# A change to a kernel

A Trainium2 kernel in raw Bass. Each change is traced through the code before it is run; then its result is given, and at the end why.

## The inputs

From the reference program:

~~~python
kernel_name = 'mk_xattn_seq_d1_seqx_r8_f6de38'
~~~

The reference program's inputs, by name, type and shape:

~~~text
x: float32 [32, 56, 512]
ctx_4096: float32 [32, 1500, 512]
mask_BxS2_ik0: int32 [32, 1500]
L0_xattn_Wq: float32 [512, 512]
L0_xattn_bq: float32 [512]
L0_xattn_Wk: float32 [512, 512]
L0_xattn_bk: float32 [512]
L0_xattn_Wv: float32 [512, 512]
L0_xattn_bv: float32 [512]
L0_xattn_Wo: float32 [512, 512]
L0_xattn_bo: float32 [512]
L0_xattn_ln_g: float32 [512]
L0_xattn_ln_b: float32 [512]
~~~

## The kernel

This version passes the check below. Parts that the changes do not touch are left out, as marked.

~~~python
from contextlib import ExitStack
import concourse.bass as bass
from concourse import mybir
F32 = mybir.dt.float32
F32R = mybir.dt.float32r
I32 = mybir.dt.int32
ALU = mybir.AluOpType
ACT = mybir.ActivationFunctionType
AX = mybir.AxisListType
P = 128
B, L, S, D = 32, 56, 1500, 512
NH, HD = 32, 16
KT = D // P
NG = 4
HG = NH // NG
SC = 125
NC_ = S // SC
NP = 6
SP_ = S // NP
NQ = 3
SQ = S // NQ
CQ = NC_ // NQ
NR = 3
NV = 3
DH = D // 2
HW = HG * L
HALF = HW // 2
VW = HD + 1
NQB = 4
BPB = B // NQB
ROWS = B * L
NT = ROWS // P
EPS = 1e-5
MASKED = -3.0e38
FLOOR = -1.0e38
MQ = HW // 4
def build_program(nc, ctxT, maskT, xT, x_rows, wqT, wkT, wvT, woT, bq, bk, bv_col, bo, ln_g,
                  ln_b, ident_in, head_mask_in, den_sel_in, q_scratch, att_scratch, out):
    with ExitStack() as ctx:
        def sb(name, shape, dt=F32):
            return ctx.enter_context(nc.sbuf_tensor(name + "_sb", shape, dt))
        def psum(name, shape):
            return ctx.enter_context(nc.psum_tensor(name, shape, F32))
        def sem(name):
            return ctx.enter_context(nc.semaphore(name))
        s_buf = sb("s_buf", [P, 2, NC_, HW])
        k_a = sb("k_a", [P, S], F32R)
        k_b = sb("k_b", [P, S], F32R)
        v_sb = sb("v_sb", [P, NC_, NH, VW])
        qd_hi = sb("qd_hi", [P, 2, 2, HALF], F32R)
        qd_lo = sb("qd_lo", [P, 2, 2, HALF], F32R)
        q_raw = sb("q_raw", [P, NG, 2, L])
        q_hi = sb("q_hi", [P, NG, 2, L], F32R)
        q_lo = sb("q_lo", [P, NG, 2, L])
        mx = sb("mx", [P, 2, HW])
        mx_one = sb("mx_one", [P, HW])
        col_max = sb("col_max", [MQ, 4])
        diag_hi = sb("diag_hi", [MQ, 4, MQ], F32R)
        diag_lo = sb("diag_lo", [MQ, 4, MQ], F32R)
        col_hi = sb("col_hi", [MQ, 4], F32R)
        col_lo = sb("col_lo", [MQ, 4])
        mask_i = sb("mask_i", [P, NC_], I32)
        mask_bias = sb("mask_bias", [P, NC_])
        o_raw = sb("o_raw", [P, 2 * L])
        o_rec = sb("o_rec", [P, 2 * L])
# ... lines 66 to 69 left out
        head_mask = sb("head_mask", [P, 4])
# ... lines 71 to 73 left out
        bk_sb = sb("bk_sb", [P, KT])
        bv_sb = sb("bv_sb", [P, NG, 2])
        with ExitStack() as projections:
            def sb_proj(name, shape, dt=F32):
                return projections.enter_context(nc.sbuf_tensor(name + "_sb", shape, dt))
# ... lines 79 to 85 left out
        wo_out = sb("wo_out", [P, KT, D])
        bo_out = sb("bo_out", [P, D])
        assert 4 * (KT + 1) * D <= 4 * NR * KT * SP_
        att = sb("att", [P, KT, ROWS])
# ... lines 90 to 100 left out
        wv_raw = stage[:, KT * D:2 * KT * D]
        wq_raw = stage[:, 2 * KT * D:3 * KT * D].rearrange("p (k n) -> p k n", k=KT)
        NX = BPB * L
        x_at = 3 * KT * D
        x_raw = stage[:, x_at:x_at + 2 * KT * NX].rearrange("p (s k n) -> p s k n", s=2, k=KT)
        q_stage = v_sb[:, :, :, :].rearrange("p c h w -> p (c h w)")[:, 0:4 * NX].rearrange(
            "p (s n) -> p s n", s=4)
        ps_k = psum("ps_k", [P, 512])
        ps_v = psum("ps_v", [P, 512])
        ps_score = [psum(f"ps_score{i}", [P, 512]) for i in range(4)]
        ps_o = psum("ps_o", [P, 512])
        ps_max = psum("ps_max", [P, 512])
        weights_loaded = sem("weights_loaded")
        wq_loaded = sem("wq_loaded")
        consts_loaded = sem("consts_loaded")
        x_loaded = [sem(f"x_loaded{i}") for i in range(2)]
# ... lines 117 to 122 left out
        q_stored = [sem(f"q_stored{i}") for i in range(4)]
        raw_loaded = [sem(f"raw_loaded{i}") for i in range(NR)]
        batch_loaded = sem("batch_loaded")
        c_hi_ready = sem("c_hi_ready")
        c_lo_ready = sem("c_lo_ready")
        q_hi_ready = sem("q_hi_ready")
# ... lines 129 to 132 left out
        k_hi_ready = sem("k_hi_ready")
        k_lo_ready = sem("k_lo_ready")
        vproj_done = sem("vproj_done")
        v_ready = sem("v_ready")
        scores_done = sem("scores_done")
        s_ready = sem("s_ready")
# ... lines 139 to 161 left out
        y_ready = sem("y_ready")
# ... lines 163 to 168 left out
        yg_ready = sem("yg_ready")
        yo_ready = sem("yo_ready")
        out_stored = sem("out_stored")
        NMAX = 6
        SH = 4
        NSH = NC_ // SH
        QDMA = 32
        BATCH_DMA = QDMA + 16
        NT_ATT = (0, 4, NT - 1, NT)
        assert (NT - 1) * P <= (B - 1) * L
        NB = 6
        EX = 8
        block = ctx.enter_context(nc.Block())
        @block.sync
        def _(sp):
            sp.dma_start(wq_raw, wqT.rearrange("p (k n) -> p k n", k=KT)).then_inc(wq_loaded, 16)
            sp.dma_start(x_raw[:, 0], xT[0]).then_inc(x_loaded[0], 16)
            for dst, src in ((ident[:, :], ident_in), (head_mask[:, :], head_mask_in),
                             (den_sel[:, :], den_sel_in), (bq_sb[:, :], bq), (bk_sb[:, :], bk),
                             (bv_sb[:, :, :], bv_col.rearrange("p (g s) -> p g s", g=NG))):
                sp.dma_start(dst, src).then_inc(consts_loaded, 16)
            sp.dma_start(x_raw[:, 1], xT[1]).then_inc(x_loaded[1], 16)
            sp.dma_start(wk_raw, wkT).then_inc(weights_loaded, 16)
            sp.dma_start(wv_raw, wvT).then_inc(weights_loaded, 16)
            def load_piece(b, i, first):
                if not (first and i < NR):
                    sp.wait_ge(c_hi_ready, b * NP + (i + 1 - NR))
                    sp.wait_ge(c_lo_ready, b * NP + (i + 1 - NR))
                sp.dma_start(raw[:, i % NR], ctxT[bass.ds(b, 1), i].rearrange(
                    "o p k n -> (o p) k n")).then_inc(raw_loaded[i % NR], 16)
            def load_queries(b, first):
                if not first:
                    sp.wait_ge(q_lo_ready, b)
                    sp.wait_ge(mask_ready, b)
                for half in range(2):
                    sp.dma_start(q_raw[64 * half:64 * half + 64], q_scratch[bass.ds(b, 1)].rearrange(
                        "o p g s l -> (o p) g s l")).then_inc(batch_loaded, 16)
                sp.dma_start(mask_i[0:SC, :], maskT[bass.ds(b, 1)].rearrange(
                    "o p c -> (o p) c")).then_inc(batch_loaded, 16)
            def store_attention(b):
                sp.wait_ge(o_ready, (b + 1) * NG)
                for j in range(4):
                    sp.dma_start(
                        att_scratch[:, j, :, bass.ds(b, 1)].rearrange("s d o l -> d s (o l)"),
                        o_out[32 * j:32 * j + HD].rearrange("p g s l -> p (g s) l"),
                    ).then_inc(att_stored, 16)
            for i in range(NR):
                load_piece(0, i, True)
            for n in range(NQB):
                for g in range(NG):
                    i = n * NG + g
                    sp.wait_ge(q_evicted, i + 1)
                    for s in range(2):
                        sp.dma_start(
                            q_scratch[n * BPB:(n + 1) * BPB, :, g, s].rearrange("b p l -> p b l"),
                            q_stage[64 * s:64 * s + 64, i % 4].rearrange("p (b l) -> p b l", b=BPB),
                        ).then_inc(q_stored[i % 4], 16)
                if n + 2 < NQB:
                    sp.wait_ge(qproj_done, (n + 1) * NG)
                    sp.dma_start(x_raw[:, n % 2], xT[n + 2]).then_inc(x_loaded[n % 2], 16)
                if n == 0:
                    for i in range(4):
                        sp.wait_ge(q_stored[i], 32)
                    load_queries(0, True)
                if n == 2:
                    for i in range(NR, NP):
                        load_piece(0, i, True)
            for i in range(4):
                sp.wait_ge(q_stored[i], 32 * NQB)
            for i in range(NP):
                if i == NR:
                    load_queries(1, False)
                load_piece(1, i, False)
            with sp.Fori(1, B - 1) as b:
                store_attention(b - 1)
# ... lines 244 to 249 left out
            sp.wait_ge(c_lo_ready, B * NP)
            sp.dma_start(wo_out[:, :, :], woT.rearrange("p (k n) -> p k n", k=KT)).then_inc(wo_loaded, 16)
            sp.dma_start(bo_out[:, :], bo.partition_broadcast(P)).then_inc(wo_loaded, 16)
            def load_att(i):
                rows = slice(NT_ATT[i] * P, NT_ATT[i + 1] * P)
                sp.dma_start(att[:, :, rows], att_scratch.rearrange(
                    "(k s) j d b l -> (s j d) k (b l)", k=KT)[:, :, rows]).then_inc(att_loaded[i], 16)
            def load_x(i):
                tiles = slice(i * (NT // 2), (i + 1) * (NT // 2))
                sp.dma_start(y[:, tiles], x_rows.rearrange("(i p) n -> p i n", p=P)[:, tiles]).then_inc(
                    x_in[i], 16)
            sp.wait_ge(kproj_done, B * NG * NQ)
            sp.wait_ge(vproj_done, B * NG * NV)
            sp.wait_ge(att_stored, 64 * (B - 1))
# ... lines 264 to 272 left out
            def store_tiles(n, count):
                sp.wait_ge(yo_ready, n + count)
                sp.dma_start(out[bass.ds(n * P, count * P)].rearrange("(i p) n -> p i n", p=P),
                             y[:, bass.ds(n, count)]).then_inc(out_stored, 16)
            with sp.Fori(0, NT // 2 - 1) as i:
                store_tiles(i * 2, 2)
# ... lines 279 to 282 left out
        def _(pe):
            pe.wait_ge(wq_loaded, 16)
            for n in range(NQB):
                pe.wait_ge(x_loaded[n % 2], 16 * (n // 2 + 1))
                for g in range(NG):
                    i = n * NG + g
                    if i >= 4:
                        pe.wait_ge(q_evicted, i - 3)
                    for k in range(KT):
                        mm = nc.tensor.matmul(ps_score[i % 4][:, 0:NX], wq_raw[:, k, g * P:(g + 1) * P],
                                              x_raw[:, n % 2, k], start=(k == 0), stop=(k == KT - 1))
                    mm.then_inc(qproj_done, 1)
            pe.wait_ge(consts_loaded, 96)
            pe.wait_ge(memsets_done, 3)
            pe.wait_ge(weights_split_hi, 2)
            pe.wait_ge(weights_split_lo, 2)
            def project_k(t, b, g, q, first, between=None):
# ... lines 300 to 302 left out
                if not (first and g == 0 and q == 0):
                    pe.wait_ge(k_lo_ready, t * NQ + q)
                bank = ps_k[:, 0:SQ]
                keys = slice(q * SQ, (q + 1) * SQ)
                cols = slice(g * P, (g + 1) * P)
                for k in range(KT):
# ... lines 309 to 312 left out
                    mm = nc.tensor.matmul(bank, wk_lo[:, k, cols], c_hi[:, k, keys], start=False,
                                          stop=(k == KT - 1))
                mm.then_inc(kproj_done, 1)
            def project_v(t, g, n, first):
                if not (first and g == 0 and n == 0):
                    pe.wait_ge(v_ready, t * NV + n)
                half = slice((g // 2) * DH, (g // 2 + 1) * DH)
                for c in range(2):
# ... lines 321 to 323 left out
                    for k in range(KT):
                        hi, lo = c_hi[:, k, keys], c_lo[:, k, keys]
                        nc.tensor.matmul(bank, hi, wv_hi[:, k, half], start=(k == 0), stop=False)
                        nc.tensor.matmul(bank, hi, wv_lo[:, k, half], start=False, stop=False)
                        mm = nc.tensor.matmul(bank, lo, wv_hi[:, k, half], start=False,
                                              stop=(k == KT - 1))
                mm.then_inc(vproj_done, 1)
            def scores(t, g, c, first):
                if c == 0:
                    pe.wait_ge(qd_ready, t + 1)
                if c % CQ == 0:
                    pe.wait_ge(k_hi_ready, 2 * (t * NQ + c // CQ + 1))
                    pe.wait_ge(k_lo_ready, t * NQ + c // CQ + 1)
                if not (first and g == 0 and c < 4):
                    pe.wait_ge(s_ready, t * NC_ + c - 3)
                bank = ps_score[c % 4]
                for s, kk in enumerate((k_a, k_b)):
                    w = kk[:, c * SC:(c + 1) * SC]
                    o = bank[0:SC, s * HALF:(s + 1) * HALF]
                    nc.tensor.matmul(o, w, qd_hi[:, g % 2, s], start=True, stop=False)
                    mm = nc.tensor.matmul(o, w, qd_lo[:, g % 2, s], start=False, stop=True)
                mm.then_inc(scores_done, 1)
            def max_transposes(t):
                pe.wait_ge(max_step, (t + 1) * NMAX)
                if not (isinstance(t, int) and t == 0):
                    pe.wait_ge(shifted, t * NSH)
                for i in range(4):
                    mm = nc.tensor.transpose(ps_max[0:MQ, i * SC:(i + 1) * SC],
                                             mx_one[0:SC, i * MQ:(i + 1) * MQ], ident[0:SC, 0:SC])
                mm.then_inc(maxT_done, 1)
            def max_spread(t):
                pe.wait_ge(diag_ready, t + 1)
                top = ps_max[0:SC, 0:HW]
                nc.tensor.matmul(top, ones[0:MQ, 0:SC], diag_hi[:, :, :].rearrange("p a n -> p (a n)"),
                                 start=True, stop=False)
                nc.tensor.matmul(top, ones[0:MQ, 0:SC], diag_lo[:, :, :].rearrange("p a n -> p (a n)"),
                                 start=False, stop=True).then_inc(spread_done, 1)
            def times_v(t, g, c):
                if c == 0:
# ... lines 363 to 377 left out
                if c == NC_ - 1:
                    mm.then_inc(pv_done, 1)
            def denominators(t):
                pe.wait_ge(o_raw_ready, t + 1)
                nc.tensor.matmul(ps_o[:, 2 * L:4 * L], den_sel[:, :], o_raw[:, :], start=True,
                                 stop=True, skip_group_check=True).then_inc(den_done, 1)
            def step(b, g, first):
                t = b * NG + g
                begun = not (first and g == 0)
                ended = not (first and g < 2)
                project_k(t, b, g, 0, first)
                if not (first and g < 3):
                    denominators(t - 3)
                project_v(t, g, 0, first)
                project_k(t, b, g, 1, first, between=t - 1 if begun else None)
                project_v(t, g, 1, first)
                if begun:
                    max_spread(t - 1)
                project_k(t, b, g, 2, first)
                project_v(t, g, 2, first)
                for c0 in range(0, NC_, SH):
                    for c in range(c0, c0 + SH):
                        if ended:
                            times_v(t - 2, (g - 2) % NG, c)
                    for c in range(c0, c0 + SH):
                        scores(t, g, c, first)
            for g in range(NG):
                step(0, g, True)
            with pe.Fori(1, B) as b:
                for g in range(NG):
                    step(b, g, False)
            def out_tile(n, bank):
                for k in range(KT):
                    mm = nc.tensor.matmul(bank[:, :], att[:, k, n * P:(n + 1) * P], wo_out[:, k],
                                          start=(k == 0), stop=(k == KT - 1))
                mm.then_inc(out_done, 1)
            banks = [ps_k, ps_v] + ps_score
            last = B * NG - 1
            pe.wait_ge(wo_loaded, 32)
            pe.wait_ge(att_loaded[0], 16)
            pe.wait_ge(k_lo_ready, B * NG * NQ)
            out_tile(0, banks[0])
            denominators(last - 2)
            for c in range(NC_):
                times_v(last - 1, NG - 2, c)
            max_transposes(last)
            denominators(last - 1)
            pe.wait_ge(v_ready, B * NG * NV)
            out_tile(1, banks[1])
            max_spread(last)
            pe.wait_ge(s_ready, B * NG * NC_)
            out_tile(2, banks[2])
            for c in range(NC_):
# ... lines 431 to 435 left out
            out_tile(5, banks[5])
            pe.wait_ge(y_ready, 1)
            out_tile(6, banks[0])
            pe.wait_ge(y_ready, 2)
            out_tile(7, banks[1])
            for n in range(NB + 2, NT - 2):
                pe.wait_ge(y_ready, n - 1)
                out_tile(n, banks[n % 2])
            pe.wait_ge(y_ready, NT - 3)
            out_tile(NT - 2, banks[0])
            pe.wait_ge(att_loaded[2], 16)
            pe.wait_ge(y_ready, NT - 2)
            out_tile(NT - 1, banks[1])
        @block.scalar
        def _(act):
            def split_hi(b, i, first):
                act.wait_ge(raw_loaded[i % NR], (b * 2 + i // NR + 1) * 16)
                if not first:
                    act.wait_ge(kproj_done, (b * NG - 1) * NQ + i // 2 + 1)
                    if i >= NV:
                        act.wait_ge(vproj_done, (b * NG - 1) * NV + i - NV + 1)
                nc.scalar.copy(c_hi[:, :, i * SP_:(i + 1) * SP_], raw[:, i % NR]).then_inc(c_hi_ready, 1)
            act.wait_ge(consts_loaded, 96)
            nc.scalar.mul(bq_scaled[:, :], bq_sb[:, :], HD ** -0.5).then_inc(bq_ready, 1)
            act.wait_ge(bq_ready, 1)
            for i in range(NQB * NG):
                if i == 4:
                    act.wait_ge(weights_loaded, 32)
                    nc.scalar.copy(wk_hi[:, :, :].rearrange("p k n -> p (k n)"), wk_raw).then_inc(weights_split_hi, 1)
                if i == 5:
                    nc.scalar.copy(wv_hi[:, :, :].rearrange("p k n -> p (k n)"), wv_raw).then_inc(weights_split_hi, 1)
                if i >= 6 and i % 2 == 0 and i < 12:
                    split_hi(0, (i - 6) // 2, True)
                act.wait_ge(qproj_done, i + 1)
                if i >= 4:
                    act.wait_ge(q_stored[i % 4], 32 * (i // 4))
                nc.scalar.activation(q_stage[:, i % 4], ps_score[i % 4][:, 0:NX], ACT.Identity,
                                     bias=bq_scaled[:, i % NG:i % NG + 1],
                                     scale=HD ** -0.5).then_inc(q_evicted, 1)
            def round_queries(b):
                act.wait_ge(batch_loaded, (b + 1) * BATCH_DMA)
                if not (isinstance(b, int) and b == 0):
                    act.wait_ge(qd_ready, b * NG)
                nc.scalar.copy(q_hi[:, :, :, :], q_raw[:, :, :, :]).then_inc(q_hi_ready, 1)
            def evict_k_hi(t, g, q, first):
                act.wait_ge(kproj_done, t * NQ + q + 1)
                if not (first and g == 0) and q == 0:
                    act.wait_ge(scores_done, t * NC_)
                cols = slice(q * SQ, (q + 1) * SQ)
                bank = ps_k
                nc.scalar.activation(k_a[0:64, cols], bank[0:64, 0:SQ], ACT.Identity,
                                     bias=bk_sb[0:64, g:g + 1]).then_inc(k_hi_ready, 1)
                nc.scalar.activation(k_b[64:128, cols], bank[64:128, 0:SQ], ACT.Identity,
                                     bias=bk_sb[64:128, g:g + 1]).then_inc(k_hi_ready, 1)
            def exps(t, g, i):
                act.wait_ge(shifted, t * NSH + i + 1)
                part = s_buf[0:SC, g % 2, i * SH:(i + 1) * SH]
                nc.scalar.activation(part, part, ACT.Exp).then_inc(exp_done, 1)
            def evict_v(t, g, n, first):
                act.wait_ge(vproj_done, t * NV + n + 1)
                if not first and g % 2 == 0 and n == 0:
                    act.wait_ge(pv_done, t - 2)
                c = (g % 2) * 2 * NV + 2 * n
                heads = slice((g // 2) * (NH // 2), (g // 2 + 1) * (NH // 2))
                nc.scalar.copy(v_sb[0:SC, c:c + 2, heads, 0:HD], ps_v[0:SC, :].rearrange(
                    "p (c h d) -> p c h d", c=2, d=HD)).then_inc(v_ready, 1)
            def evict_scores(t, b, g, c0, c1):
                if g == 0 and c0 == 0:
                    act.wait_ge(mask_ready, b + 1)
                for c in range(c0, c1):
                    act.wait_ge(scores_done, t * NC_ + c + 1)
                    nc.scalar.activation(s_buf[0:SC, g % 2, c], ps_score[c % 4][0:SC, 0:HW],
                                         ACT.Identity, bias=mask_bias[0:SC, c:c + 1]).then_inc(s_ready, 1)
            for i in range(NR, NP):
                split_hi(0, i, True)
            round_queries(0)
            def step(b, g, first, last):
                t = b * NG + g
                begun = not (first and g == 0)
                if g == 0 and not first:
                    split_hi(b, 4, False)
                    split_hi(b, 5, False)
                evict_k_hi(t, g, 0, first)
                evict_v(t, g, 0, first)
                if g == 3 and not last:
                    round_queries(b + 1)
                    split_hi(b + 1, 0, False)
                    split_hi(b + 1, 1, False)
                evict_k_hi(t, g, 1, first)
                evict_v(t, g, 1, first)
                if g == 3 and not last:
                    split_hi(b + 1, 2, False)
                if begun:
                    exps(t - 1, (g - 1) % NG, 0)
                evict_k_hi(t, g, 2, first)
                if g == 3 and not last:
                    split_hi(b + 1, 3, False)
                if begun:
                    exps(t - 1, (g - 1) % NG, 1)
                evict_v(t, g, 2, first)
                evict_scores(t, b, g, 0, EX)
                if begun:
                    exps(t - 1, (g - 1) % NG, 2)
                evict_scores(t, b, g, EX, NC_)
            act.wait_ge(weights_split_lo, 2)
            act.wait_ge(memsets_done, 3)
            for g in range(NG):
                step(0, g, True, False)
# ... lines 544 to 550 left out
            def root(n, s):
                act.wait_ge(mv_ready, n + 1)
                nc.scalar.activation(std[:, s:s + 1], mv[:, s, 1:2], ACT.Sqrt,
                                     bias=eps[:, :]).then_inc(std_ready, 1)
            def scale(n, s):
                act.wait_ge(nmean_ready, n + 1)
                row = y[:, bass.ds(n, 1)].rearrange("p a n -> p (a n)")
                nc.scalar.activation(row, row, ACT.Identity, bias=nmean[:, s:s + 1],
                                     scale=rstd[:, s:s + 1]).then_inc(yn_ready, 1)
            act.wait_ge(eps_set, 1)
            root(0, 0)
            with act.Fori(0, NT // 2 - 1) as i:
# ... lines 563 to 570 left out
        def _(dve):
            nc.vector.memset(ps_o[:, :], 0.0).then_inc(memsets_done, 1)
            nc.vector.memset(ones[:, :].bitcast(F32), 1.0).then_inc(memsets_done, 1)
            for hi, lo, w, n in ((wk_hi, wk_lo, wk_raw, 1), (wv_hi, wv_lo, wv_raw, 2)):
                dve.wait_ge(weights_split_hi, n)
                nc.vector.tensor_tensor(lo[:, :, :].rearrange("p k n -> p (k n)"), w,
                                        hi[:, :, :].rearrange("p k n -> p (k n)").bitcast(F32),
                                        ALU.subtract).then_inc(weights_split_lo, 1)
            for i in range(4):
                dve.wait_ge(q_stored[i], 32 * NQB)
            nc.vector.memset(v_sb[:, :, :, HD:VW], 1.0).then_inc(memsets_done, 1)
            def evict_k_lo(t, g, q):
                dve.wait_ge(k_hi_ready, 2 * (t * NQ + q) + 1)
                cols = slice(q * SQ, (q + 1) * SQ)
                bank = ps_k
                nc.vector.scalar_tensor_tensor(
                    out=k_a[64:128, cols], in0=bank[0:64, 0:SQ], scalar=bk_sb[0:64, g:g + 1],
                    in1=k_a[0:64, cols].bitcast(F32), op0=ALU.add, op1=ALU.subtract)
                dve.wait_ge(k_hi_ready, 2 * (t * NQ + q) + 2)
                nc.vector.scalar_tensor_tensor(
                    out=k_b[0:64, cols], in0=bank[64:128, 0:SQ], scalar=bk_sb[64:128, g:g + 1],
                    in1=k_b[64:128, cols].bitcast(F32), op0=ALU.add, op1=ALU.subtract).then_inc(k_lo_ready, 1)
            def chunk_max(t, g, first):
                part = s_buf[0:SC, g % 2]
                acc = mx[0:SC]
                for i in range(5):
                    if i == 4 and not (first and g < 2):
                        take_output(t - 2)
                    dve.wait_ge(s_ready, t * NC_ + 2 * i + 4)
                    if i:
                        dve.wait_ge(max_step, t * NMAX + i)
                    nc.vector.tensor_tensor(acc, part[:, 2 * i + 2:2 * i + 4], acc if i else part[:, 0:2],
                                            ALU.max).then_inc(max_step, 1)
            def last_max(t):
                acc = mx[0:SC]
                if not (isinstance(t, int) and t == 0):
                    dve.wait_ge(maxT_done, t)
                dve.wait_ge(max_step, t * NMAX + 5)
                nc.vector.scalar_tensor_tensor(out=mx_one[0:SC], in0=acc[:, 0], scalar=FLOOR, in1=acc[:, 1],
                                               op0=ALU.max, op1=ALU.max).then_inc(max_step, 1)
            def mask_to_bias(b):
                dve.wait_ge(batch_loaded, (b + 1) * BATCH_DMA)
                if not (isinstance(b, int) and b == 0):
                    dve.wait_ge(s_ready, b * NG * NC_)
                nc.vector.tensor_scalar(mask_bias[0:SC, :], mask_i[0:SC, :], 0, MASKED, ALU.is_equal,
                                        ALU.mult).then_inc(mask_ready, 1)
            def partition_max(t):
                dve.wait_ge(maxT_done, t + 1)
                nc.vector.tensor_reduce(col_max[:, :], ps_max[0:MQ, 0:4 * SC].rearrange(
                    "p (a n) -> p a n", a=4), AX.X, ALU.max).then_inc(colmax_ready, 1)
                dve.wait_ge(colmax_ready, t + 1)
                nc.vector.tensor_copy(col_hi[:, :], col_max[:, :]).then_inc(colhi_ready, 1)
                for dst, src in ((diag_hi, col_hi[:, :].bitcast(F32)), (diag_lo, col_lo[:, :])):
                    if dst is diag_hi:
                        dve.wait_ge(colhi_ready, t + 1)
                        nc.vector.tensor_tensor(col_lo[:, :], col_max[:, :], src,
                                                ALU.subtract).then_inc(collo_ready, 1)
                    else:
                        dve.wait_ge(collo_ready, t + 1)
# ... lines 630 to 633 left out
            def shift(t, g):
                dve.wait_ge(spread_done, t + 1)
                top = ps_max[0:SC, 0:HW].unsqueeze(1).to_broadcast([SC, SH, HW])
                for i in range(NSH):
                    part = s_buf[0:SC, g % 2, i * SH:(i + 1) * SH]
                    nc.vector.tensor_tensor(part, part, top, ALU.subtract).then_inc(shifted, 1)
            def take_output(t):
                dve.wait_ge(pv_done, t + 1)
                if not (isinstance(t, int) and t == 0):
                    dve.wait_ge(mul_ready, t)
                nc.vector.tensor_copy(o_raw[:, :], ps_o[:, 0:2 * L]).then_inc(o_raw_ready, 1)
            def normalise(t, g, b):
                dve.wait_ge(den_done, t + 1)
                nc.vector.reciprocal(o_rec[:, :], ps_o[:, 2 * L:4 * L]).then_inc(rec_ready, 1)
                dve.wait_ge(rec_ready, t + 1)
                nc.vector.tensor_tensor(o_mul[:, :], o_raw[:, :], o_rec[:, :], ALU.mult).then_inc(mul_ready, 1)
                dve.wait_ge(mul_ready, t + 1)
                if g == 0 and not (isinstance(b, int) and b == 0):
                    dve.wait_ge(att_stored, b * 64)
                nc.vector.tensor_tensor(
                    o_out[:, g], o_mul[:, :].rearrange("p (s l) -> p s l", s=2),
                    bv_sb[:, g].unsqueeze(2).to_broadcast([P, 2, L]), ALU.add).then_inc(o_ready, 1)
            def step(b, g, first, last):
                t = b * NG + g
                begun = not (first and g == 0)
                evict_k_lo(t, g, 0)
                if begun:
                    last_max(t - 1)
                if not (first and g < 3):
                    normalise(t - 3, (g - 3) % NG, b if g == 3 else b - 1)
                if begun:
                    partition_max(t - 1)
                evict_k_lo(t, g, 1)
                if begun:
                    shift(t - 1, (g - 1) % NG)
                evict_k_lo(t, g, 2)
                chunk_max(t, g, first)
                if g == 3 and not last:
                    mask_to_bias(b + 1)
# ... lines 673 to 678 left out
            for g in range(NG):
                step(B - 1, g, False, True)
            last = B * NG - 1
            normalise(last - 2, NG - 3, B - 1)
            last_max(last)
            partition_max(last)
            take_output(last - 1)
            shift(last, NG - 1)
            normalise(last - 1, NG - 2, B - 1)
            banks = [ps_k, ps_v] + ps_score
            def tile_sum(n, s, bank):
                row = y[:, bass.ds(n, 1)].rearrange("p a n -> p (a n)")
                dve.wait_ge(out_done, n + 1)
                dve.wait_ge(xb_ready, n + 1)
                nc.vector.tensor_tensor(row, bank[:, :], row, ALU.add).then_inc(y_ready, 1)
                dve.wait_ge(wo_loaded, 32)
                dve.wait_ge(y_ready, n + 1)
                nc.vector.bn_stats(stats[:, :], row).then_inc(stats_ready, 1)
                dve.wait_ge(wo_loaded, 32)
                dve.wait_ge(stats_ready, n + 1)
                nc.vector.bn_aggr(mv[:, s], stats[:, :]).then_inc(mv_ready, 1)
            def tile_scale(n, s):
                dve.wait_ge(std_ready, n + 1)
                nc.vector.reciprocal(rstd[:, s:s + 1], std[:, s:s + 1]).then_inc(rstd_ready, 1)
                dve.wait_ge(rstd_ready, n + 1)
                nc.vector.scalar_tensor_tensor(
                    out=nmean[:, s:s + 1], in0=mv[:, s, 0:1], scalar=-1.0, in1=rstd[:, s:s + 1],
                    op0=ALU.mult, op1=ALU.mult).then_inc(nmean_ready, 1)
            def tile_gain(n):
                row = y[:, bass.ds(n, 1)].rearrange("p a n -> p (a n)")
                dve.wait_ge(yn_ready, n + 1)
                nc.vector.tensor_tensor(row, row, g_out[:, :], ALU.mult).then_inc(yg_ready, 1)
            dve.wait_ge(vproj_done, B * NG * NV)
            nc.vector.memset(eps[:, :], EPS).then_inc(eps_set, 1)
            tile_sum(0, 0, banks[0])
            tile_sum(1, 1, banks[1])
# ... lines 715 to 735 left out
        def _(pool):
            def split_lo(b, i):
                pool.wait_ge(c_hi_ready, b * NP + i + 1)
                keys = slice(i * SP_, (i + 1) * SP_)
                nc.gpsimd.tensor_tensor(c_lo[:, :, keys], raw[:, i % NR], c_hi[:, :, keys].bitcast(F32),
                                        ALU.subtract).then_inc(c_lo_ready, 1)
            def split_queries(b):
                pool.wait_ge(q_hi_ready, b + 1)
                nc.gpsimd.tensor_tensor(q_lo[:, :, :, :], q_raw[:, :, :, :], q_hi[:, :, :, :].bitcast(F32),
                                        ALU.subtract).then_inc(q_lo_ready, 1)
            def query_blocks(t, b, g, first):
                if not (first and g < 2):
                    pool.wait_ge(scores_done, (t - 1) * NC_)
                pool.wait_ge(q_lo_ready, b + 1)
                for dst, src in ((qd_hi, q_hi), (qd_lo, q_lo)):
                    for s in range(2):
                        q = src[:, g, s] if src is q_lo else src[:, g, s].bitcast(F32)
                        last = nc.gpsimd.tensor_tensor(
                            dst[:, g % 2, s].rearrange("p (h l) -> p h l", h=4),
                            q.unsqueeze(1).to_broadcast([P, 4, L]),
                            head_mask[:, :].unsqueeze(2).to_broadcast([P, 4, L]), ALU.mult)
                last.then_inc(qd_ready, 1)
            pool.wait_ge(consts_loaded, 96)
            for i in range(NP):
                split_lo(0, i)
            split_queries(0)
            query_blocks(0, 0, 0, True)
            def step(b, g, first, last):
                t = b * NG + g
                if g == 0 and not first:
                    split_lo(b, 4)
                    split_lo(b, 5)
                if g < 3:
                    query_blocks(t + 1, b, g + 1, first)
                elif not last:
                    split_queries(b + 1)
                    query_blocks(t + 1, b + 1, 0, False)
                    for i in range(4):
                        split_lo(b + 1, i)
# ... lines 775 to 781 left out
            def add_bo(i):
                pair = y[:, bass.ds(i * 2, 2)]
                nc.gpsimd.tensor_tensor(pair, pair, bo_out[:, :].unsqueeze(1).to_broadcast([P, 2, D]),
                                        ALU.add).then_inc(xb_ready, 2)
            def add_ln_b(n):
                row = y[:, bass.ds(n, 1)].rearrange("p a n -> p (a n)")
                pool.wait_ge(yg_ready, n + 1)
                nc.gpsimd.tensor_tensor(row, row, b_out[:, :], ALU.add).then_inc(yo_ready, 1)
            pool.wait_ge(wo_loaded, 32)
            pool.wait_ge(x_in[0], 16)
# ... lines 792 to 799 left out
def kernel(x, ctx_4096, mask_BxS2_ik0, L0_xattn_Wq, L0_xattn_bq, L0_xattn_Wk, L0_xattn_bk,
# ... lines 801 to 804 left out
    def c(a):
        return np.ascontiguousarray(a)
    def weight(w):
        return c(np.asarray(w).T.reshape(KT, P, D).transpose(1, 0, 2).reshape(P, KT * D))
    def column(v):
        return c(np.asarray(v).reshape(KT, P).T)
    x = np.asarray(x)
    context = np.asarray(ctx_4096)
    rows = np.arange(P)
    head_mask = ((rows[:, None] % 64) // HD == np.arange(4)[None, :]).astype(np.float32)
# ... lines 815 to 818 left out
    arrays = {
# ... lines 820 to 826 left out
        "bo": c(L0_xattn_bo), "ln_g": c(L0_xattn_ln_g), "ln_b": c(L0_xattn_ln_b),
        "ident": np.eye(P, dtype=np.float32), "head_mask": head_mask, "den_sel": den_sel,
    }
    nc = bacc.Bacc("TRN2", target_bir_lowering=False, num_devices=1)
    ap = {n: nc.dram_tensor(n, a.shape, mybir.dt.from_np(a.dtype), kind="ExternalInput").ap()
          for n, a in arrays.items()}
    q_scratch = nc.dram_tensor("q_scratch", (B, 64, NG, 2, L), F32, kind="Internal").ap()
    att_scratch = nc.dram_tensor("att_scratch", (NG * 2, 4, HD, B, L), F32, kind="Internal").ap()
    out = nc.dram_tensor("out", (ROWS, D), F32, kind="ExternalOutput").ap()
    build_program(nc, ap["ctxT"], ap["maskT"], ap["xT"], ap["x_rows"], ap["wqT"], ap["wkT"],
                  ap["wvT"], ap["woT"], ap["bq"], ap["bk"], ap["bv_col"], ap["bo"], ap["ln_g"],
                  ap["ln_b"], ap["ident"], ap["head_mask"], ap["den_sel"], q_scratch, att_scratch, out)
    r = run_bass_kernel_spmd(nc, [arrays], core_ids=[0])
    return r.results[0]["out"].reshape(B, L, D)
~~~

## The check

Each version is built for the chip and then run in the instruction-level simulator with its race detector on. The run must end, and the outputs must be finite and agree with the reference within bounds. A version can fail by a data race, a semaphore race, a deadlock, NaN or inf, wrong values, a read of memory that it has not written, or a refusal by the build. The simulator fills memory that was never written with NaN and refuses most reads of bytes that still belong to an earlier tile. The race detector takes semaphore waits and drains, with what follows from them, as order. Queue order serves between TensorE's matmuls and transposes, except in the row-tile case below; on another engine it does not order a compute instruction's write after an earlier compute instruction's read, whatever the distance. It also counts as data races, when nothing orders them, two engines on one PSUM bank and 32-partition quadrant, reads included; two matmuls from different row tiles of one tiling mode into one bank and quadrant; and two Pool instructions in which different Q7 cores both read or both write the same 16 partitions, the cores being counted from each operand's start partition. A wait on an engine's compute instruction covers its earlier compute instructions. Most reads of SBUF or PSUM bytes last written under another tensor's name are refused, padding included.

## Change 1, to the kernel above

~~~diff
--- before.py
+++ after.py
@@ -44,14 +44,14 @@
         def sem(name):
             return ctx.enter_context(nc.semaphore(name))
         s_buf = sb("s_buf", [P, 2, NC_, HW])
-        k_a = sb("k_a", [P, S], F32R)
-        k_b = sb("k_b", [P, S], F32R)
+        k_hi = sb("k_hi", [P, S], F32R)
+        k_lo = sb("k_lo", [P, S], F32R)
         v_sb = sb("v_sb", [P, NC_, NH, VW])
-        qd_hi = sb("qd_hi", [P, 2, 2, HALF], F32R)
-        qd_lo = sb("qd_lo", [P, 2, 2, HALF], F32R)
-        q_raw = sb("q_raw", [P, NG, 2, L])
-        q_hi = sb("q_hi", [P, NG, 2, L], F32R)
-        q_lo = sb("q_lo", [P, NG, 2, L])
+        qd_hi = sb("qd_hi", [P, 2, HALF], F32R)
+        qd_lo = sb("qd_lo", [P, 2, HALF], F32R)
+        q_raw = sb("q_raw", [P, NG, L])
+        q_hi = sb("q_hi", [P, NG, L], F32R)
+        q_lo = sb("q_lo", [P, NG, L])
         mx = sb("mx", [P, 2, HW])
         mx_one = sb("mx_one", [P, HW])
         col_max = sb("col_max", [MQ, 4])
@@ -107,7 +107,7 @@
             "p (s n) -> p s n", s=4)
         ps_k = psum("ps_k", [P, 512])
         ps_v = psum("ps_v", [P, 512])
-        ps_score = [psum(f"ps_score{i}", [P, 512]) for i in range(4)]
+        ps_score = [psum(f"ps_score{i}", [P, 2, 512]) for i in range(2)]
         ps_o = psum("ps_o", [P, 512])
         ps_max = psum("ps_max", [P, 512])
         weights_loaded = sem("weights_loaded")
@@ -172,8 +172,7 @@
         NMAX = 6
         SH = 4
         NSH = NC_ // SH
-        QDMA = 32
-        BATCH_DMA = QDMA + 16
+        BATCH_DMA = 32
         NT_ATT = (0, 4, NT - 1, NT)
         assert (NT - 1) * P <= (B - 1) * L
         NB = 6
@@ -200,9 +199,8 @@
                 if not first:
                     sp.wait_ge(q_lo_ready, b)
                     sp.wait_ge(mask_ready, b)
-                for half in range(2):
-                    sp.dma_start(q_raw[64 * half:64 * half + 64], q_scratch[bass.ds(b, 1)].rearrange(
-                        "o p g s l -> (o p) g s l")).then_inc(batch_loaded, 16)
+                sp.dma_start(q_raw[:, :, :], q_scratch[bass.ds(b, 1)].rearrange(
+                    "o p g l -> (o p) g l")).then_inc(batch_loaded, 16)
                 sp.dma_start(mask_i[0:SC, :], maskT[bass.ds(b, 1)].rearrange(
                     "o p c -> (o p) c")).then_inc(batch_loaded, 16)
             def store_attention(b):
@@ -218,23 +216,21 @@
                 for g in range(NG):
                     i = n * NG + g
                     sp.wait_ge(q_evicted, i + 1)
-                    for s in range(2):
-                        sp.dma_start(
-                            q_scratch[n * BPB:(n + 1) * BPB, :, g, s].rearrange("b p l -> p b l"),
-                            q_stage[64 * s:64 * s + 64, i % 4].rearrange("p (b l) -> p b l", b=BPB),
-                        ).then_inc(q_stored[i % 4], 16)
+                    sp.dma_start(q_scratch[n * BPB:(n + 1) * BPB, :, g].rearrange("b p l -> p b l"),
+                                 q_stage[:, i % 4].rearrange("p (b l) -> p b l", b=BPB),
+                                 ).then_inc(q_stored[i % 4], 16)
                 if n + 2 < NQB:
                     sp.wait_ge(qproj_done, (n + 1) * NG)
                     sp.dma_start(x_raw[:, n % 2], xT[n + 2]).then_inc(x_loaded[n % 2], 16)
                 if n == 0:
                     for i in range(4):
-                        sp.wait_ge(q_stored[i], 32)
+                        sp.wait_ge(q_stored[i], 16)
                     load_queries(0, True)
                 if n == 2:
                     for i in range(NR, NP):
                         load_piece(0, i, True)
             for i in range(4):
-                sp.wait_ge(q_stored[i], 32 * NQB)
+                sp.wait_ge(q_stored[i], 16 * NQB)
             for i in range(NP):
                 if i == NR:
                     load_queries(1, False)
@@ -289,7 +285,7 @@
                     if i >= 4:
                         pe.wait_ge(q_evicted, i - 3)
                     for k in range(KT):
-                        mm = nc.tensor.matmul(ps_score[i % 4][:, 0:NX], wq_raw[:, k, g * P:(g + 1) * P],
+                        mm = nc.tensor.matmul(ps_score[i % 4 // 2][:, i % 2, 0:NX], wq_raw[:, k, g * P:(g + 1) * P],
                                               x_raw[:, n % 2, k], start=(k == 0), stop=(k == KT - 1))
                     mm.then_inc(qproj_done, 1)
             pe.wait_ge(consts_loaded, 96)
@@ -332,16 +328,16 @@
                 if c == 0:
                     pe.wait_ge(qd_ready, t + 1)
                 if c % CQ == 0:
-                    pe.wait_ge(k_hi_ready, 2 * (t * NQ + c // CQ + 1))
                     pe.wait_ge(k_lo_ready, t * NQ + c // CQ + 1)
-                if not (first and g == 0 and c < 4):
-                    pe.wait_ge(s_ready, t * NC_ + c - 3)
-                bank = ps_score[c % 4]
-                for s, kk in enumerate((k_a, k_b)):
-                    w = kk[:, c * SC:(c + 1) * SC]
-                    o = bank[0:SC, s * HALF:(s + 1) * HALF]
-                    nc.tensor.matmul(o, w, qd_hi[:, g % 2, s], start=True, stop=False)
-                    mm = nc.tensor.matmul(o, w, qd_lo[:, g % 2, s], start=False, stop=True)
+                if c % 2 == 0 and not (first and g == 0 and c < 4):
+                    pe.wait_ge(s_ready, t * NC_ + c - 2)
+                keys = slice(c * SC, (c + 1) * SC)
+                for n, (kk, qd) in enumerate(((k_hi, qd_hi), (k_hi, qd_lo), (k_lo, qd_hi))):
+                    for s in range(2):
+                        rows = slice(64 * s, 64 * s + 64)
+                        mm = nc.tensor.matmul(
+                            ps_score[c // 2 % 2][0:SC, s, c % 2 * HALF:(c % 2 + 1) * HALF],
+                            kk[rows, keys], qd[rows, g % 2], start=(n == 0), stop=(n == 2))
                 mm.then_inc(scores_done, 1)
             def max_transposes(t):
                 pe.wait_ge(max_step, (t + 1) * NMAX)
@@ -408,10 +404,10 @@
                     step(b, g, False)
             def out_tile(n, bank):
                 for k in range(KT):
-                    mm = nc.tensor.matmul(bank[:, :], att[:, k, n * P:(n + 1) * P], wo_out[:, k],
+                    mm = nc.tensor.matmul(bank, att[:, k, n * P:(n + 1) * P], wo_out[:, k],
                                           start=(k == 0), stop=(k == KT - 1))
                 mm.then_inc(out_done, 1)
-            banks = [ps_k, ps_v] + ps_score
+            banks = [ps_k[:, :], ps_v[:, :]] + [ps_score[i][:, j] for i in range(2) for j in range(2)]
             last = B * NG - 1
             pe.wait_ge(wo_loaded, 32)
             pe.wait_ge(att_loaded[0], 16)
@@ -468,25 +464,22 @@
                     split_hi(0, (i - 6) // 2, True)
                 act.wait_ge(qproj_done, i + 1)
                 if i >= 4:
-                    act.wait_ge(q_stored[i % 4], 32 * (i // 4))
-                nc.scalar.activation(q_stage[:, i % 4], ps_score[i % 4][:, 0:NX], ACT.Identity,
+                    act.wait_ge(q_stored[i % 4], 16 * (i // 4))
+                nc.scalar.activation(q_stage[:, i % 4], ps_score[i % 4 // 2][:, i % 2, 0:NX], ACT.Identity,
                                      bias=bq_scaled[:, i % NG:i % NG + 1],
                                      scale=HD ** -0.5).then_inc(q_evicted, 1)
             def round_queries(b):
                 act.wait_ge(batch_loaded, (b + 1) * BATCH_DMA)
                 if not (isinstance(b, int) and b == 0):
                     act.wait_ge(qd_ready, b * NG)
-                nc.scalar.copy(q_hi[:, :, :, :], q_raw[:, :, :, :]).then_inc(q_hi_ready, 1)
+                nc.scalar.copy(q_hi[:, :, :], q_raw[:, :, :]).then_inc(q_hi_ready, 1)
             def evict_k_hi(t, g, q, first):
                 act.wait_ge(kproj_done, t * NQ + q + 1)
                 if not (first and g == 0) and q == 0:
                     act.wait_ge(scores_done, t * NC_)
                 cols = slice(q * SQ, (q + 1) * SQ)
-                bank = ps_k
-                nc.scalar.activation(k_a[0:64, cols], bank[0:64, 0:SQ], ACT.Identity,
-                                     bias=bk_sb[0:64, g:g + 1]).then_inc(k_hi_ready, 1)
-                nc.scalar.activation(k_b[64:128, cols], bank[64:128, 0:SQ], ACT.Identity,
-                                     bias=bk_sb[64:128, g:g + 1]).then_inc(k_hi_ready, 1)
+                nc.scalar.activation(k_hi[:, cols], ps_k[:, 0:SQ], ACT.Identity,
+                                     bias=bk_sb[:, g:g + 1]).then_inc(k_hi_ready, 1)
             def exps(t, g, i):
                 act.wait_ge(shifted, t * NSH + i + 1)
                 part = s_buf[0:SC, g % 2, i * SH:(i + 1) * SH]
@@ -503,8 +496,9 @@
                 if g == 0 and c0 == 0:
                     act.wait_ge(mask_ready, b + 1)
                 for c in range(c0, c1):
-                    act.wait_ge(scores_done, t * NC_ + c + 1)
-                    nc.scalar.activation(s_buf[0:SC, g % 2, c], ps_score[c % 4][0:SC, 0:HW],
+                    act.wait_ge(scores_done, t * NC_ + (c | 1) + 1)
+                    nc.scalar.activation(s_buf[0:SC, g % 2, c].rearrange("p (s n) -> p s n", s=2),
+                                         ps_score[c // 2 % 2][0:SC, :, c % 2 * HALF:(c % 2 + 1) * HALF],
                                          ACT.Identity, bias=mask_bias[0:SC, c:c + 1]).then_inc(s_ready, 1)
             for i in range(NR, NP):
                 split_hi(0, i, True)
@@ -577,19 +571,14 @@
                                         hi[:, :, :].rearrange("p k n -> p (k n)").bitcast(F32),
                                         ALU.subtract).then_inc(weights_split_lo, 1)
             for i in range(4):
-                dve.wait_ge(q_stored[i], 32 * NQB)
+                dve.wait_ge(q_stored[i], 16 * NQB)
             nc.vector.memset(v_sb[:, :, :, HD:VW], 1.0).then_inc(memsets_done, 1)
             def evict_k_lo(t, g, q):
-                dve.wait_ge(k_hi_ready, 2 * (t * NQ + q) + 1)
+                dve.wait_ge(k_hi_ready, t * NQ + q + 1)
                 cols = slice(q * SQ, (q + 1) * SQ)
-                bank = ps_k
                 nc.vector.scalar_tensor_tensor(
-                    out=k_a[64:128, cols], in0=bank[0:64, 0:SQ], scalar=bk_sb[0:64, g:g + 1],
-                    in1=k_a[0:64, cols].bitcast(F32), op0=ALU.add, op1=ALU.subtract)
-                dve.wait_ge(k_hi_ready, 2 * (t * NQ + q) + 2)
-                nc.vector.scalar_tensor_tensor(
-                    out=k_b[0:64, cols], in0=bank[64:128, 0:SQ], scalar=bk_sb[64:128, g:g + 1],
-                    in1=k_b[64:128, cols].bitcast(F32), op0=ALU.add, op1=ALU.subtract).then_inc(k_lo_ready, 1)
+                    out=k_lo[:, cols], in0=ps_k[:, 0:SQ], scalar=bk_sb[:, g:g + 1],
+                    in1=k_hi[:, cols].bitcast(F32), op0=ALU.add, op1=ALU.subtract).then_inc(k_lo_ready, 1)
             def chunk_max(t, g, first):
                 part = s_buf[0:SC, g % 2]
                 acc = mx[0:SC]
@@ -685,12 +674,12 @@
             take_output(last - 1)
             shift(last, NG - 1)
             normalise(last - 1, NG - 2, B - 1)
-            banks = [ps_k, ps_v] + ps_score
+            banks = [ps_k[:, :], ps_v[:, :]] + [ps_score[i][:, j] for i in range(2) for j in range(2)]
             def tile_sum(n, s, bank):
                 row = y[:, bass.ds(n, 1)].rearrange("p a n -> p (a n)")
                 dve.wait_ge(out_done, n + 1)
                 dve.wait_ge(xb_ready, n + 1)
-                nc.vector.tensor_tensor(row, bank[:, :], row, ALU.add).then_inc(y_ready, 1)
+                nc.vector.tensor_tensor(row, bank, row, ALU.add).then_inc(y_ready, 1)
                 dve.wait_ge(wo_loaded, 32)
                 dve.wait_ge(y_ready, n + 1)
                 nc.vector.bn_stats(stats[:, :], row).then_inc(stats_ready, 1)
@@ -741,19 +730,18 @@
                                         ALU.subtract).then_inc(c_lo_ready, 1)
             def split_queries(b):
                 pool.wait_ge(q_hi_ready, b + 1)
-                nc.gpsimd.tensor_tensor(q_lo[:, :, :, :], q_raw[:, :, :, :], q_hi[:, :, :, :].bitcast(F32),
+                nc.gpsimd.tensor_tensor(q_lo[:, :, :], q_raw[:, :, :], q_hi[:, :, :].bitcast(F32),
                                         ALU.subtract).then_inc(q_lo_ready, 1)
             def query_blocks(t, b, g, first):
                 if not (first and g < 2):
                     pool.wait_ge(scores_done, (t - 1) * NC_)
                 pool.wait_ge(q_lo_ready, b + 1)
                 for dst, src in ((qd_hi, q_hi), (qd_lo, q_lo)):
-                    for s in range(2):
-                        q = src[:, g, s] if src is q_lo else src[:, g, s].bitcast(F32)
-                        last = nc.gpsimd.tensor_tensor(
-                            dst[:, g % 2, s].rearrange("p (h l) -> p h l", h=4),
-                            q.unsqueeze(1).to_broadcast([P, 4, L]),
-                            head_mask[:, :].unsqueeze(2).to_broadcast([P, 4, L]), ALU.mult)
+                    q = src[:, g] if src is q_lo else src[:, g].bitcast(F32)
+                    last = nc.gpsimd.tensor_tensor(
+                        dst[:, g % 2].rearrange("p (h l) -> p h l", h=4),
+                        q.unsqueeze(1).to_broadcast([P, 4, L]),
+                        head_mask[:, :].unsqueeze(2).to_broadcast([P, 4, L]), ALU.mult)
                 last.then_inc(qd_ready, 1)
             pool.wait_ge(consts_loaded, 96)
             for i in range(NP):
@@ -830,7 +818,7 @@
     nc = bacc.Bacc("TRN2", target_bir_lowering=False, num_devices=1)
     ap = {n: nc.dram_tensor(n, a.shape, mybir.dt.from_np(a.dtype), kind="ExternalInput").ap()
           for n, a in arrays.items()}
-    q_scratch = nc.dram_tensor("q_scratch", (B, 64, NG, 2, L), F32, kind="Internal").ap()
+    q_scratch = nc.dram_tensor("q_scratch", (B, P, NG, L), F32, kind="Internal").ap()
     att_scratch = nc.dram_tensor("att_scratch", (NG * 2, 4, HD, B, L), F32, kind="Internal").ap()
     out = nc.dram_tensor("out", (ROWS, D), F32, kind="ExternalOutput").ap()
     build_program(nc, ap["ctxT"], ap["maskT"], ap["xT"], ap["x_rows"], ap["wqT"], ap["wkT"],
~~~

### Trace

**Step 1. The diff, hunk by hunk.**
- `k_a`/`k_b` become `k_hi`/`k_lo`, both [128, 1500]. `qd_*` lose one dimension ([P, 2, 224]), and `q_raw`, `q_hi`, `q_lo` become [P, 4, 56].
- `ps_score` goes from four one-bank tensors to two of [P, 2, 512].
- `BATCH_DMA` goes from 48 to 32. There is one query load and one `q_scratch` store per piece, so `q_stored` counts by 16.
- The Q projection indexes `ps_score[i % 4 // 2][:, i % 2]`.
- `scores` drops its `k_hi_ready` wait, waits on `s_ready` only at even `c`, and issues six matmuls with 64 contraction rows.
- `out_tile`, `tile_sum` and both `banks` lists pass APs.
- `evict_k_hi` and `evict_k_lo` become one instruction each over 128 partitions, so `k_hi_ready` counts one per piece.
- `evict_scores` waits for the pair `(c | 1) + 1` and reads two banks.
- `query_blocks` makes one multiply per destination. `q_scratch` becomes (B, P, NG, L).

**Step 2. Space.** PSUM has `ps_k` 1, `ps_v` 1, `ps_score` 2 × 2, `ps_o` 1 and `ps_max` 1, so 8 banks. Each [2, 512] fp32 tensor is exactly 4 KiB per partition, so index `j` selects a whole bank. SBUF shrinks.

**Step 3. Query path.** NX = 8 × 56 = 448. The store sends `q_stage[:, i % 4]` as [128, 8, 56] to `q_scratch[n*8:(n+1)*8, :, g]`, permuted to p, b, l. The load "o p g l -> (o p) g l" gives [128, 4, 56], matching `q_raw`, and all 128 partitions are written.

Can a reader get ahead? For n = 0 SP waits 16 on each of four semaphores before `load_queries(0)`; before batch 1 it waits 64 on each. ACT at i = 4 waits 16 and at i = 15 waits 48, each the stores issued so far into that slot. The next store needs `q_evicted` for the new piece, so no later increment can satisfy those waits. DVE's 64 is the final total.

**Step 4. `batch_loaded`.** Query plus mask is 2 × 16 = 32. Batch 0 ends at 32 and batch 31 at 1024, matching `(b + 1) * BATCH_DMA`. Loading batch b waits for `q_lo_ready` b and `mask_ready` b, so both consumers of batch b − 1 have passed their waits and read their bytes.

**Step 5. Query blocks.** `head_mask` uses `(rows % 64) // HD`: partitions 0–63 select heads 0–3 and 64–127 select heads 4–7. One multiply over `[P, 4, L]` therefore leaves a block per half in `qd[:, g % 2]`. All Pool operands start at partition 0, so core k keeps its own 16 partitions.

The slot of block t was last read by scores t − 2; `scores_done >= (t - 1) * NC_` covers them. `q_hi` is rewritten after `qd_ready >= b * NG`, and that increment is on the last multiply. `q_lo` is rewritten after `q_hi_ready`, which follows that same wait. Closed on both buffers.

**Step 6. K eviction.** For piece q, ACT writes `k_hi[:, cols]` and increments to t*3 + q + 1; DVE waits exactly that value, then reads `ps_k` and `k_hi`. ACT and DVE no longer overlap on that bank. Next, `project_k` waits `k_lo_ready >= t * NQ + q`, which implies both reads ended (its left-out lines are not needed for this).

At q = 0 ACT waits `scores_done >= t * NC_` before overwriting `k_hi`. DVE's write of `k_lo` follows that through `k_hi_ready`. DVE's read of the old `k_hi` is before `k_lo_ready`, which `scores` waited for. The DVE operands are one PSUM input, one SBUF input and an SBUF scalar, all at partition 0, which is legal.

**Step 7. Is the removed `k_hi_ready` wait in `scores` needed?** `k_lo_ready >= t * NQ + c // CQ + 1` can rise only after DVE waited for the same piece of `k_hi`, so the order follows transitively. SQ = 500 = 4 × 125, so c = 0, 4 and 8 begin the pieces.

**Step 8. Row tiles and banks.** `kk[rows, keys]` and `qd[rows, g % 2]` start together at partition 0 or 64, giving two 64-row tiles. The Trainium skill's PSUM page says two TensorE writes from different row tiles of one tiling mode into one bank and quadrant collide. Here the output index is `[0:SC, s, ...]`: s = 0 always writes bank 0 of the pair and s = 1 always bank 1, for both parities of `c` and all three products. They never share a bank.

Does `start` for odd `c` destroy even `c`? It clears bits over the whole bank, not the data. The even group already had `stop` at n = 2, on the same row tile, where queue order holds. The odd half is columns 224–447, disjoint from 0–223. Within a group only n = 0 starts, and the two open groups of s are in different banks.

**Step 9. Score synchronisation.** First trip, t = 0: chunks 0–3 fill both tensors without `s_ready`. Their banks held Q pieces 12–15, evicted by ACT before it produced the first `k_hi_ready`, so `k_lo_ready` covers those reads. c = 4 waits for 2: chunks 0 and 1 are evicted. c = 6 waits for 4, c = 8 for 6.

At t = 1, c = 0 waits for 10, covering chunks 8 and 9 of t = 0; c = 2 waits for 12. At t = 127, c = 10 waits for 1532, which covers chunk 7.

On the ACT side, c = 0 waits for `scores_done` 2 and c = 1 for 2; both banks are finished before either is read. PE returns to the pair only after both evictions. The increment is on the s = 1 matmul; the Trainium skill's tensor page states that matmuls complete in program order, so the s = 0 tile is covered.

**Step 10. Deadlock?** An odd chunk needs no wait between it and its even partner, so every pair completes. c = 4 needs only evictions of 0 and 1, which ACT can do after c = 1. `evict_scores(0, 8)` needs scores up to 7, and PE at 6 needs eviction of 3. The `shifted` and `exps` waits depend on t − 1, not the current chunks. The last DVE maximum waits for `s_ready` t*12 + 12 after `pv_done`, and PE issues those products before scores 8–11. `times_v` is partly left out, but its order in `step` is unchanged. No cycle appears.

**Step 11. Values and layout.** The columns for s and h map to `s*224 + h*56 + l`; ACT writes "p (s n)" in that order, matching readers of HW. The old two products gave (hi + lo)(hi + lo); the new three omit only lo × lo, a product of two rounding residues. That is far below either retained correction.

**Step 12. Tail.** `banks` has six [128, 512] APs in the same order, used by PE and DVE alike. `out_tile(2, ...)` comes after `s_ready >= B * NG * NC_`, so score reads have ended. The earlier `out_tile(0, ...)` uses `ps_k` after all `k_lo_ready`. The partly left-out `kernel` lines do not carry the new scratch shape, which is printed.

**Step 13. Weighing.** No fault was found. The riskiest access is the pair of 64-row tiles running together; `ps_score[c // 2 % 2][0:SC, s, ...]` keeps them in separate banks, and the even-chunk `s_ready` wait with ACT's `(c | 1) + 1` protects reuse. The forecast is a pass, with residual doubt about the builder's treatment of fp32r row tiles.

Verdict before the run: it passes the check (chance of passing: 86 in 100).

### Result

The version passed the check.

## Why change 1 passed

A near version failed with a data race:

~~~text
PsumBankConflict: PSUM bank conflict (core 0): Activation READ(ps_score0) and the earlier PE WRITE(ps_score0) both use PSUM bank 2, partitions 0-31, and nothing orders them: the earlier instruction is PE instruction #183 and engine Activation is only synchronized with PE instructions through #178.
Prior Instruction I-515 :  PE Matmult out=[dt.float32@ps_score0_set+224:[[1024, 125], [1, 224]]] in=[dt.float32r@qd_hi_sb_set:[[448, 64], [1, 224]], dt.float32r@k_lo_sb_set+125:[[1500, 64], [1, 125]]] start_tensor_calc=False stop_tensor_calc=True tile_size=(64, 128) tile_position=(0, 0) 
[cut]
~~~

From that version to this one:

~~~diff
--- before.py
+++ after.py
@@ -497,5 +497,5 @@
                     act.wait_ge(mask_ready, b + 1)
                 for c in range(c0, c1):
-                    act.wait_ge(scores_done, t * NC_ + c + 1)
+                    act.wait_ge(scores_done, t * NC_ + (c | 1) + 1)
                     nc.scalar.activation(s_buf[0:SC, g % 2, c].rearrange("p (s n) -> p s n", s=2),
                                          ps_score[c // 2 % 2][0:SC, :, c % 2 * HALF:(c % 2 + 1) * HALF],
~~~

The riskiest place is the two chunks sharing banks. Chunk `c` writes columns `c % 2 * HALF` onward in both banks of `ps_score[c // 2 % 2]`, so an even chunk and the odd one after it lie in the same two banks. ACT reads both banks with one instruction. `scores_done, t * NC_ + (c | 1) + 1` makes the read of an even chunk wait until its odd partner is written too.

PE is held back by `s_ready, t * NC_ + c - 2` at even `c`: the new pair starts only after both chunks that last used the tensor are evicted.

The near version waited for `t * NC_ + c + 1`. Its message names a PE write to `ps_score0` at offset 224 with `k_lo` from key 125: chunk 1, third product, `s = 0`. That is the fifth of chunk 1's six matmuls, #183, while ACT was synchronised only through #178, the last matmul of chunk 0. The columns were disjoint, but the rule, in the check and on the Trainium skill's PSUM page, goes by bank and quadrant. In the kernel before the change `ps_score[c % 4]` gave neighbouring chunks separate banks, so `c + 1` sufficed there.

The two 64-row tiles stay apart because `s` selects the bank.

The trace in hindsight. The forecast was right. Step 9 decided it: both banks of a pair are finished before ACT reads either, and PE returns only after both evictions. Step 8 closed the row-tile conflict through the index `s`. The recount agrees: `c = 4` waits for 2, `c = 0` at `t = 1` for 10, and `c = 10` at `t = 127` for 1532. The last doubt, how the builder treats fp32r row tiles, is settled for build and simulator by the pass; a chip was not run. Some lines are left out: parts of `times_v`, the loop that loads later queries and the loops that run the ACT, DVE and Pool steps after batch 0. Steps 4, 9 and 10 took them as they were, and the diff does not touch them; for `times_v` step 10 said so.

To carry over. When two results are packed into disjoint columns of one PSUM bank, check that a reader on another engine waits for every earlier write to that bank and quadrant, not only for its own columns, and that a later write there waits for all the readers before it.
